# A change to a kernel

A Trainium2 kernel in Tile for eight cores. Each change is traced through the code before it is run; then its result is given, and at the end why.

## The inputs

From the reference program:

~~~python
kernel_name = 'mk_prb_d1_jaxref_r8_732617'
~~~

The reference program's inputs, by name, type and shape, before any split over the cores:

~~~text
L0_attn_x: bfloat16 [4, 1024, 256]
L0_attn_w_qkv: bfloat16 [6144, 256]
L0_attn_w_out: bfloat16 [256, 2048]
L0_ffn_up_kernel: bfloat16 [256, 1024]
L0_ffn_up_bias: bfloat16 [1024]
L0_ffn_down_kernel: bfloat16 [1024, 256]
L0_ffn_down_bias: bfloat16 [256]
~~~

## The kernel

This version passes the check below.

~~~python
import math
import numpy as np
import concourse.bass as bass
import concourse.tile as tile
from concourse import mybir
from concourse.replica_groups import get_cc_xor_peer_info
BF = mybir.dt.bfloat16
F16 = mybir.dt.float16
F32 = mybir.dt.float32
I32 = mybir.dt.int32
U16 = mybir.dt.uint16
ACT = mybir.ActivationFunctionType
ALU = mybir.AluOpType
AX = mybir.AxisListType
S = 1024
D = 256
HD = 128
NH = 8
SCALE = 1.0 / math.sqrt(HD)
SHIFT = 16.0
RCP_MIN, RCP_MAX = 1e-30, 1e18
ORDER = [(h, q) for h in range(5) for q in range(2)] + [(h, q) for q in range(2) for h in range(5, 8)]
def input_shard_spec():
    b = ("core_a", "core_b")
    return {
        "L0_attn_x": (b, None, None),
        "L0_attn_w_out": (None, "hbm"),
        "L0_ffn_up_kernel": (None, "hbm"),
        "L0_ffn_up_bias": ("hbm",),
        "L0_ffn_down_kernel": ("hbm", None),
    }
def _tables():
    inv = 1.0 / 10000.0 ** (np.arange(0, HD, 2, dtype=np.float64) / HD)
    pos = np.arange(S).reshape(128, 8).T.reshape(-1)
    f = np.outer(inv, pos.astype(np.float64))
    cos = np.concatenate([np.cos(f), np.cos(f)], 0)
    sin = np.concatenate([np.sin(f), -np.sin(f)], 0)
    return [a.astype(np.float16) for a in (np.eye(128), cos, sin)]
def kernel(tc, ins, outs):
    nc = tc.nc
    out = outs[0]
    x, wqkv, wout = ins["L0_attn_x"], ins["L0_attn_w_qkv"], ins["L0_attn_w_out"]
    upk, upb = ins["L0_ffn_up_kernel"], ins["L0_ffn_up_bias"]
    dnk, dnb = ins["L0_ffn_down_kernel"], ins["L0_ffn_down_bias"]
    eyeh_d, cos_d, sin_d = [
        nc.inline_tensor(a, name=n) for a, n in zip(_tables(), ("eyeh_c", "cos_c", "sin_c"))
    ]
    from contextlib import ExitStack
    with ExitStack() as st:
        cst = st.enter_context(tc.sbuf_pool(name="cst", bufs=1))
        shr = st.enter_context(tc.sbuf_pool(name="shr", bufs=1))
        work = st.enter_context(tc.sbuf_pool(name="work", bufs=2))
        pps = st.enter_context(tc.sbuf_pool(name="pp", bufs=2))
        ps_s = st.enter_context(tc.psum_pool(name="ps_s", bufs=2))
        ps_o = st.enter_context(tc.psum_pool(name="ps_o", bufs=1))
        ps_m = st.enter_context(tc.psum_pool(name="ps_m", bufs=2))
        V, A, P, G = nc.vector, nc.scalar, nc.tensor, nc.gpsimd
        A.preload_act_table_set("natural_log_exp_and_others")
        x_sb = cst.tile([128, 8, D], BF, name="x_sb")
        xr = x[0].rearrange("(p t) d -> p t d", p=128)
        eyeh = cst.tile([128, 128], F16, name="eyeh")
        cos = cst.tile([128, S], F16, name="cos")
        sin = cst.tile([128, S], F16, name="sin")
        wT = cst.tile([128, 2, 24 * 128], BF, name="wT")
        woT = cst.tile([128, NH, D], BF, name="woT")
        for t in range(0, 8, 2):
            nc.sync.dma_start(out=x_sb[:, t : t + 2], in_=xr[:, t : t + 2])
        nc.scalar.dma_start(out=eyeh[:], in_=eyeh_d[:])
        nc.scalar.dma_start(out=sin[:], in_=sin_d[:])
        nc.scalar.dma_start(out=cos[:], in_=cos_d[:])
        pid = nc.sync.partition_id()
        half = pid % 2
        def load_w(g, a, b):
            nc.sync.dma_start_transpose(
                out=wT[:, :, (g * 8 + a) * 128 : (g * 8 + b) * 128],
                in_=wqkv[bass.ds(half * 1024 + g * 2048 + a * 128, (b - a) * 128), :],
            )
        load_w(1, 0, 1)
        load_w(0, 0, 1)
        load_w(2, 0, 4)
        load_w(1, 1, 4)
        load_w(0, 1, 4)
        load_w(2, 4, 8)
        load_w(1, 4, 8)
        load_w(0, 4, 8)
        nc.sync.dma_start_transpose(out=woT[:], in_=wout[:, :])
        ff = cst.tile([128, 2048], BF, name="ff")
        nc.sync.dma_start(
            out=ff[:, 0:1024].rearrange("p (t n) -> p t n", t=2),
            in_=upk[:, :].rearrange("(t p) n -> p t n", p=128),
        )
        nc.sync.dma_start(
            out=ff[:, 1024:2048].rearrange("p (t n) -> p t n", t=4),
            in_=dnk[:, :].rearrange("(t p) n -> p t n", p=128),
        )
        ub_b = cst.tile([128, 4], BF, name="ub_b")
        with nc.allow_non_contiguous_dma("bias"):
            nc.sync.dma_start(out=ub_b[:], in_=upb[:].rearrange("(t p) -> p t", p=128))
        db_b = cst.tile([128, D], BF, name="db_b")
        nc.sync.dma_start(out=db_b[:], in_=dnb[:].partition_broadcast(128))
        ub = cst.tile([128, 4], F32, name="ub")
        db_h = cst.tile([128, D], F32, name="db_h")
        zero = cst.tile([128, 512], F16, name="zero")
        nc.gpsimd.memset(zero[:], 0.0)
        shift = cst.tile([128, 1], F32, name="shift")
        nc.gpsimd.memset(shift[:], -SHIFT)
        eps = cst.tile([128, 1], F32, name="eps")
        nc.gpsimd.memset(eps[:], 1e-5)
        st.enter_context(
            tc.manual_schedule(
                engines={
                    mybir.EngineType.PE,
                    mybir.EngineType.Activation,
                    mybir.EngineType.DVE,
                    mybir.EngineType.Pool,
                }
            )
        )
        st6 = cst.tile([128, 8, 6], F32, name="st6")
        mv = cst.tile([128, 8, 2], F32, name="mv")
        lnv = cst.tile([128, 8], F32, name="lnv")
        rstd = cst.tile([128, 8], F32, name="rstd")
        nmr = cst.tile([128, 8], F32, name="nmr")
        xn = cst.tile([128, 8, D], F16, name="xn")
        xnT = cst.tile([128, 2, S], F16, name="xnT")
        v_sb = cst.tile([128, 8, NH, 130], F16, name="v_sb")
        G.memset(v_sb[:, :, :, 128:129], 1.0)
        qk = cst.tile([128, 2 * NH, S], F16, name="qk")
        oT = cst.tile([128, NH, S], F16, name="oT")
        rcp = cst.tile([128, NH, 8], F32, name="rcp")
        hT = cst.tile([128, 4, S], BF, name="hT")
        yres = cst.tile([128, 8, D], F32, name="yres")
        ysend = cst.tile([128, 8, D], BF, name="ysend")
        fq = cst.tile([128, 2048], BF, name="fq")
        def ln_stats(t0, n):
            for t in range(t0, t0 + n):
                V.bn_stats(st6[:, t], x_sb[:, t])
        def ln_aggr(t0):
            for t in range(t0, t0 + 4):
                V.bn_aggr(mv[:, t], st6[:, t])
            ln_rstd(t0)
        def ln_rstd(t0):
            sl = slice(t0, t0 + 4)
            A.activation(lnv[:, sl], mv[:, sl, 1], ACT.Ln, bias=eps[:])
            A.activation(rstd[:, sl], lnv[:, sl], ACT.Exp, scale=-0.5)
        def ln_apply(t0):
            sl = slice(t0, t0 + 4)
            V.scalar_tensor_tensor(nmr[:, sl], mv[:, sl, 0], -1.0, rstd[:, sl], ALU.mult, ALU.mult)
            for t in (t0 + 2, t0 + 3):
                A.activation(
                    xn[:, t], x_sb[:, t], ACT.Identity, bias=nmr[:, t : t + 1], scale=rstd[:, t : t + 1]
                )
            for t in (t0, t0 + 1):
                V.tensor_scalar(
                    xn[:, t], x_sb[:, t], mv[:, t, 0:1], rstd[:, t : t + 1], ALU.subtract, ALU.mult
                )
        def warm_up():
            pw = ps_m.tile([128, 512], F32, name="pw", tag="m")
            for _ in range(10):
                P.matmul(pw[:], lhsT=zero[:, 0:128], rhs=zero[:], start=True, stop=True)
        def xn_transpose(t0):
            pt = ps_m.tile([128, 2, 4, 128], F16, name="pt", tag="m")
            for t in range(4):
                for d in range(2):
                    P.transpose(pt[:, d, t], xn[:, t0 + t, d * 128 : (d + 1) * 128], eyeh[:])
            src = pt[:].rearrange("p d t c -> p d (t c)")
            dst = xnT[:, :, t0 * 128 : t0 * 128 + 512]
            A.activation(dst[:, 0], src[:, 0], ACT.Copy)
            V.tensor_copy(dst[:, 1], src[:, 1])
        def residual(t):
            V.scalar_tensor_tensor(yres[:, t], x_sb[:, t], 0.5, db_h[:], ALU.mult, ALU.add)
        def v_proj(g, t):
            pv = ps_m.tile([128, 512], F32, name="pv", tag="m")
            for d in range(2):
                P.matmul(
                    pv[:],
                    lhsT=xnT[:, d, t * 128 : (t + 1) * 128],
                    rhs=wT[:, d, 2048 + g * 512 : 2560 + g * 512],
                    start=d == 0,
                    stop=d == 1,
                )
            dst = v_sb[:, t, g * 4 : g * 4 + 4, 0:128]
            src = pv[:].rearrange("p (h e) -> p h e", h=4)
            if t % 2:
                V.tensor_copy(dst, src)
            else:
                A.activation(dst, src, ACT.Copy)
        raws = {}
        def qk_proj(o, n):
            if o not in raws:
                raws[o] = work.tile([128, S], F16, name="raw", tag="raw")
            pq = ps_m.tile([128, 512], F32, name="pq", tag="m")
            for d in range(2):
                P.matmul(
                    pq[:],
                    lhsT=wT[:, d, o * 128 : (o + 1) * 128],
                    rhs=xnT[:, d, n * 512 : (n + 1) * 512],
                    start=d == 0,
                    stop=d == 1,
                )
            A.activation(raws[o][:, n * 512 : (n + 1) * 512], pq[:], ACT.Copy)
        def rope(o, sl, ce, ae):
            raw = raws[o]
            w = sl.stop - sl.start
            rot = work.tile([128, S], F16, name="rot", tag="rot")
            cs = work.tile([128, S], F16, name="cs", tag="cs")
            V.tensor_tensor(rot[0:64, :w], raw[64:128, sl], sin[64:128, sl], ALU.mult)
            V.tensor_tensor(rot[64:128, :w], raw[0:64, sl], sin[0:64, sl], ALU.mult)
            ce.tensor_tensor(cs[:, :w], raw[:, sl], cos[:, sl], ALU.mult)
            ae.tensor_tensor(qk[:, o, sl], cs[:, :w], rot[:, :w], ALU.add)
        s_of, p_of, o_of = {}, {}, {}
        def unit(i):
            return ORDER[i // 4] + (i % 4,)
        def scores(i):
            scores_mm(i)
            scores_exp(i)
        def scores_mm(i):
            h, qb, p = unit(i)
            if p == 0:
                p_of[h, qb] = pps.tile([128, 8, 512], BF, name="pT", tag="pT")
            s = s_of[i] = ps_s.tile([128, 2, 512], F32, name="s", tag="s")
            for j in range(2):
                kt = 2 * p + j
                P.matmul(
                    s[:, j],
                    lhsT=qk[:, NH + h, kt * 128 : (kt + 1) * 128],
                    rhs=qk[:, h, qb * 512 : (qb + 1) * 512],
                    start=True,
                    stop=True,
                )
        def scores_exp(i):
            h, qb, p = unit(i)
            A.activation(
                p_of[h, qb][:, 2 * p : 2 * p + 2],
                s_of.pop(i)[:],
                ACT.Exp,
                bias=shift[:],
                scale=SCALE,
            )
        def values(i, kts=None):
            h, qb, p = unit(i)
            if p == 0:
                o_of[h, qb] = [
                    ps_o.tile([128, 512], F32, name=f"po{k}", tag=f"po{k}") for k in range(2)
                ]
            for k in range(2):
                values_half(h, qb, k, kts or (2 * p, 2 * p + 1))
                if p == 3:
                    normalize(h, qb, k)
        def values_half(h, qb, k, kts):
            po, pT = o_of[h, qb][k], p_of[h, qb]
            for kt in kts:
                for q in range(2):
                    qt = 2 * k + q
                    P.matmul(
                        po[:, q * 129 : q * 129 + 129],
                        lhsT=pT[:, kt, qt * 128 : (qt + 1) * 128],
                        rhs=v_sb[:, kt, h, 0:129],
                        start=(kt == 0 and q == 0),
                        stop=(kt == 7),
                        skip_group_check=True,
                    )
        on_of = {}
        def normalize(h, qb, k):
            pov = o_of[h, qb][k][:, 0:258].rearrange("p (q e) -> p q e", e=129)
            r = rcp[:, h, qb * 4 + 2 * k : qb * 4 + 2 * k + 2]
            V.reciprocal(r, pov[:, :, 128])
            if k == 0:
                on_of[h, qb] = work.tile([128, 4, 128], F16, name="on", tag="on")
            V.tensor_tensor(
                on_of[h, qb][:, 2 * k : 2 * k + 2],
                pov[:, :, 0:128],
                r.unsqueeze(2).to_broadcast([128, 2, 128]),
                ALU.mult,
            )
        def o_transpose(h, qb, qts=range(4), eng=None):
            if ORDER.index((h, qb)) < 9:
                nc.sync.dma_start_transpose(
                    out=oT[:, h, qb * 512 : (qb + 1) * 512].rearrange("p (a b) -> p a b", a=4),
                    in_=on_of[h, qb][:].rearrange("p a b -> p (a b)"),
                )
                return
            pt = ps_m.tile([128, 4, 128], F16, name="pt", tag="m")
            for qt in qts:
                P.transpose(pt[:, qt], on_of[h, qb][:, qt], eyeh[:])
            a, b = qts[0], qts[-1] + 1
            dst = oT[:, h, qb * 512 + a * 128 : qb * 512 + b * 128]
            src = pt[:, a:b].rearrange("p a b -> p (a b)")
            if eng is A:
                A.activation(dst, src, ACT.Copy)
            else:
                V.tensor_copy(dst, src)
        def quantize_ops():
            T = shr.tile([128, 64, 32], BF, name="qT", offset=0)
            X = shr.tile([128, 64, 32], BF, name="qX", offset=4096)
            B = shr.tile([128, 64, 32], BF, name="qA", offset=8192)
            N = shr.tile([128, 64, 32], BF, name="qN", offset=12288)
            L = shr.tile([128, 64, 32], BF, name="qL", offset=16384)
            am = cst.tile([128, 64], F32, name="am")
            sc = cst.tile([128, 64], F32, name="sc")
            rs = cst.tile([128, 64], F32, name="rs")
            u = lambda ap: ap.bitcast(U16)
            ops = []
            for c in range(4):
                b = slice(16 * c, 16 * c + 16)
                f = slice(512 * c, 512 * c + 512)
                t, x_, a, n, l = T[:, b], X[:, b], B[:, b], N[:, b], L[:, b]
                am_, sc_, rs_ = am[:, b], sc[:, b], rs[:, b]
                bc = lambda ap: ap.unsqueeze(2).to_broadcast([128, 16, 32])
                ops += [
                    lambda t=t, f=f: V.transpose(t.rearrange("p a b -> p (a b)"), ff[:, f]),
                    lambda t=t, am_=am_: V.tensor_reduce(
                        am_, t, AX.X, ALU.max, apply_absolute_value=True
                    ),
                    lambda am_=am_: V.tensor_scalar(am_, am_, 1e-30, None, ALU.max),
                    lambda am_=am_, sc_=sc_: V.tensor_scalar(
                        sc_.bitcast(I32), am_.bitcast(I32), 0x7F800000, None, ALU.bitwise_and
                    ),
                    lambda sc_=sc_: V.tensor_scalar(sc_, sc_, 0.25, None, ALU.mult),
                    lambda sc_=sc_, rs_=rs_: V.reciprocal(rs_, sc_),
                    lambda x_=x_, t=t, rs_=rs_: V.tensor_tensor(x_, t, bc(rs_), ALU.mult),
                    lambda x_=x_, a=a: V.tensor_scalar(u(a), u(x_), 0x7FFF, None, ALU.bitwise_and),
                    lambda n=n, a=a: V.tensor_scalar(u(n), u(a), 32.0, None, ALU.add),
                    lambda n=n: V.tensor_scalar(u(n), u(n), 0x7FC0, None, ALU.bitwise_and),
                    lambda n=n: V.tensor_scalar(n, n, 1.0, 6.0, ALU.max, ALU.min),
                    lambda l=l, a=a: V.tensor_scalar(l, a, 0.25, 0.5, ALU.is_ge, ALU.mult),
                    lambda a=a: V.tensor_scalar(a, a, 0.75, 0.5, ALU.is_ge, ALU.mult),
                    lambda l=l, a=a: V.tensor_tensor(l, l, a, ALU.add),
                    lambda n=n, l=l: V.scalar_tensor_tensor(n, n, -1.0, l, ALU.add, ALU.add),
                    lambda x_=x_: V.tensor_scalar(u(x_), u(x_), 0x8000, None, ALU.bitwise_and),
                    lambda n=n, x_=x_: V.tensor_tensor(u(n), u(n), u(x_), ALU.bitwise_or),
                    lambda t=t, n=n, sc_=sc_: V.tensor_tensor(t, n, bc(sc_), ALU.mult),
                    lambda t=t, f=f: V.transpose(fq[:, f], t.rearrange("p a b -> p (a b)")),
                ]
            return ops
        upq = fq[:, 0:1024].rearrange("p (t n) -> p t n", t=2)
        dnq = fq[:, 1024:2048].rearrange("p (t n) -> p t n", t=4)
        def ffn_up(f, n):
            ph = ps_m.tile([128, 512], F32, name="ph", tag="m")
            for d in range(2):
                P.matmul(
                    ph[:],
                    lhsT=upq[:, d, f * 128 : (f + 1) * 128],
                    rhs=xnT[:, d, n * 512 : (n + 1) * 512],
                    start=d == 0,
                    stop=d == 1,
                )
            A.activation(
                hT[:, f, n * 512 : (n + 1) * 512], ph[:], ACT.Gelu_apprx_tanh, bias=ub[:, f : f + 1]
            )
        def project(t, heads, ffn, dst):
            py = ps_m.tile([128, D], F32, name="py", tag="m")
            ts_ = slice(t * 128, (t + 1) * 128)
            mm = [(hT[:, f, ts_], dnq[:, f]) for f in range(4 if ffn else 0)]
            mm += [(oT[:, h, ts_], woT[:, h]) for h in heads]
            for k, (a, b) in enumerate(mm):
                P.matmul(py[:], lhsT=a, rhs=b, start=k == 0, stop=k == len(mm) - 1)
            V.tensor_tensor(dst[:, t], py[:], yres[:, t], ALU.add)
        def project_last(c):
            ts = (4 + 2 * c, 5 + 2 * c)
            py = ps_s.tile([128, 2, 512], F32, name="s", tag="s")[:, 0]
            for j, t in enumerate(ts):
                P.matmul(
                    py[:, j * D : (j + 1) * D],
                    lhsT=oT[:, 7, t * 128 : (t + 1) * 128],
                    rhs=woT[:, 7],
                    start=True,
                    stop=True,
                )
            sl = slice(ts[0], ts[1] + 1)
            V.tensor_tensor(
                ysend[:, sl], py.rearrange("p (a b) -> p a b", a=2), yres[:, sl], ALU.add
            )
        okf = cst.tile([128, NH, 4], F32, name="okf")
        okb = cst.tile([128, NH, 4], BF, name="okb")
        ones = cst.tile([128, 1], BF, name="ones")
        G.memset(ones[:], 1.0)
        cnt = cst.tile([1, 2], F32, name="cnt")
        cjunk = cst.tile([1, 32], F32, name="cjunk")
        bad = cst.tile([1, 2], I32, name="bad")
        pq_sb = cst.tile([128, S], BF, name="pq_sb")
        pT_sb = cst.tile([128, 8, 128], BF, name="pT_sb")
        eyeb = cst.tile([128, 128], BF, name="eyeb")
        G.tensor_copy(eyeb[:], eyeh[:])
        rmax = cst.tile([128, 1], F32, name="rmax")
        rsum = cst.tile([128, 1], F32, name="rsum")
        on1 = cst.tile([128, 128], F16, name="on1")
        def check_rows(qb):
            r = rcp[:, :, qb * 4 : qb * 4 + 4]
            G.tensor_scalar(okf[:], r, RCP_MIN, None, ALU.is_ge)
            G.tensor_scalar(okb[:], r, RCP_MAX, None, ALU.is_le)
            G.tensor_tensor(okb[:], okb[:], okf[:], ALU.mult)
        def count_rows(qb):
            pm = ps_m.tile([128, 512], F32, name="pm", tag="m")
            P.matmul(
                pm[0:1, 0:32],
                lhsT=ones[:],
                rhs=okb[:].rearrange("p a b -> p (a b)"),
                start=True,
                stop=True,
            )
            A.activation(cjunk[:], pm[0:1, 0:32], ACT.Copy, accum_out=cnt[:, qb : qb + 1])
            G.tensor_scalar(bad[:, qb : qb + 1], cnt[:, qb : qb + 1], 4095.5, None, ALU.is_lt)
        def true_max(qb):
            engines = (
                mybir.EngineType.PE,
                mybir.EngineType.Activation,
                mybir.EngineType.DVE,
            )
            with tc.For_i(0, NH, hint_engines=engines) as h:
                with tc.For_i(0, 4, hint_engines=engines) as qt:
                    true_max_tile(h, qb * 512 + qt * 128)
            if qb == 1:
                for t in range(4, 8):
                    residual(t)
                    project(t, range(NH), True, ysend)
        def true_max_tile(h, q0):
            qf = qk[:].rearrange("p h s -> p (h s)")
            s = ps_s.tile([128, 2, 512], F32, name="s", tag="s")
            for n in range(2):
                P.matmul(
                    s[:, n],
                    lhsT=qf[:, bass.ds(h * S + q0, 128)],
                    rhs=qf[:, bass.ds((h + NH) * S + n * 512, 512)],
                    start=True,
                    stop=True,
                )
            V.tensor_reduce(rmax[:], s[:], AX.XY, ALU.max)
            V.tensor_scalar(rmax[:], rmax[:], -SCALE, None, ALU.mult)
            A.activation(
                pq_sb[:],
                s[:].rearrange("p a b -> p (a b)"),
                ACT.Exp,
                bias=rmax[:],
                scale=SCALE,
                accum_out=rsum[:],
            )
            V.reciprocal(rsum[:], rsum[:])
            pt = ps_m.tile([128, 8, 128], BF, name="ptb", tag="m")
            for kt in range(8):
                P.transpose(pt[:, kt], pq_sb[:, kt * 128 : (kt + 1) * 128], eyeb[:])
            V.tensor_copy(pT_sb[:], pt[:])
            po = ps_m.tile([128, 128], F32, name="pob", tag="m")
            vf = v_sb[:].rearrange("p t h e -> p t (h e)")
            for kt in range(8):
                P.matmul(
                    po[:],
                    lhsT=pT_sb[:, kt],
                    rhs=vf[:, kt, bass.ds(h * 130, 128)],
                    start=kt == 0,
                    stop=kt == 7,
                )
            V.tensor_scalar(on1[:], po[:], rsum[:], None, ALU.mult)
            pt = ps_m.tile([128, 128], F16, name="ptc", tag="m")
            P.transpose(pt[:], on1[:], eyeh[:])
            of = oT[:].rearrange("p h s -> p (h s)")
            V.tensor_copy(of[:, bass.ds(h * S + q0, 128)], pt[:])
        def guard(qb):
            flag = nc.values_load(bad[0:1, qb : qb + 1])
            with tc.If(flag != 0, preferred_fallthrough_block=False):
                true_max(qb)
        spans = [(0, 4), (4, 6), (6, 8)]
        pair, gath = [], []
        for c, (t0, t1) in enumerate(spans):
            n = (t1 - t0) * D
            pair.append(cst.tile([128, n], BF, name=f"pair{c}"))
            gath.append(cst.tile([128, 4, n], BF, name=f"gath{c}"))
        osum = cst.tile([128, 8, D], BF, name="osum")
        outv = out[:].rearrange("b (p t) d -> p b t d", p=128)
        groups = [list(range(8))]
        def route(arm, r, to):
            me = arm.logical - arm.logical % 8 + r
            return get_cc_xor_peer_info(me, r ^ to, node_id_4=arm.node_id_4)
        def arrivals(arm, senders, to):
            return sum(bin(route(arm, k, to).peer_dma_mask).count("1") for k in senders)
        def send(cc, arm, c, to, dst, src, sem):
            via = route(arm, arm.logical % 8, to)
            cc.remote_dma(
                dst,
                src,
                remote_sem=sem,
                pid=via.peer_pid,
                routing_id=via.peer_routing_id,
                dma_engine_mask=via.peer_dma_mask,
            )
        def flat(t, c):
            return t[:, spans[c][0] : spans[c][1]].rearrange("p a b -> p (a b)")
        def hop1(cc, chunks):
            for arm in tc.SwitchCoreId([mybir.EngineType.Pool], n=128):
                r = arm.logical % 8
                if r % 2:
                    for c in chunks:
                        send(cc, arm, c, r - 1, pair[c][:], flat(ysend, c), cc.sems[c])
                else:
                    cc.wait_entry_barrier(synchronizes=[])
                    for c in chunks:
                        cc.wait_inc(cc.sems[c], arrivals(arm, [r + 1], r), acquire=[pair[c][:]])
        def add_pair(c):
            V.tensor_tensor(flat(osum, c), flat(ysend, c), pair[c][:], ALU.add)
        def hop2(cc, chunks):
            for arm in tc.SwitchCoreId([mybir.EngineType.Pool], n=128):
                r = arm.logical % 8
                if r == 0:
                    for c in chunks:
                        n = arrivals(arm, (2, 4, 6), 0)
                        cc.wait_inc(cc.sems[3 + c], n, acquire=[gath[c][:]])
                elif r % 2 == 0:
                    for c in chunks:
                        send(cc, arm, c, 0, gath[c][:, r // 2], flat(osum, c), cc.sems[3 + c])
        def store(c):
            t0, t1 = spans[c]
            nc.scalar.dma_start(out=outv[:, 0, t0:t1], in_=osum[:, t0:t1])
            nc.sync.dma_start(
                out=outv[:, 1:4, t0:t1],
                in_=gath[c][:, 1:4].rearrange("p b (t d) -> p b t d", d=D),
            )
        warm_up()
        ln_stats(0, 4)
        ln_aggr(0)
        ln_stats(4, 2)
        ln_apply(0)
        ln_stats(6, 2)
        xn_transpose(0)
        ln_aggr(4)
        qk_proj(NH, 0)
        qk_proj(0, 0)
        ln_apply(4)
        rope(NH, slice(0, 512), V, V)
        xn_transpose(4)
        rope(0, slice(0, 512), G, V)
        qk_proj(NH, 1)
        rope(NH, slice(512, 1024), V, V)
        v_proj(0, 0)
        scores(0)
        v_proj(0, 2)
        scores(1)
        qk_proj(0, 1)
        v_proj(0, 1)
        rope(0, slice(512, 1024), V, V)
        v_proj(0, 3)
        fill = {i: [] for i in range(64)}
        late = {i: [] for i in range(64)}
        fill[1] += [lambda: v_proj(0, 4), lambda: v_proj(0, 5)]
        fill[2] += [lambda: v_proj(0, 6), lambda: v_proj(0, 7)]
        for h, s0 in ((1, 0), (2, 4), (3, 10), (4, 16), (5, 22), (6, 28), (7, 34)):
            for k, o in enumerate((NH + h, h)):
                for n in range(2):
                    fill[s0 + 2 * k + n] += [lambda o=o, n=n: qk_proj(o, n)]
                late[s0 + 2 * k + 1] += [
                    lambda o=o, e=V if h == 1 else G: rope(o, slice(0, S), e, e)
                ]
        for t, i in enumerate((8, 9, 14, 15, 20, 21, 26, 27)):
            fill[i] += [lambda t=t: v_proj(1, t)]
        for u in range(15):
            h, qb = ORDER[u]
            fill[4 * u + 5] += [lambda h=h, qb=qb: o_transpose(h, qb)]
        for t in range(8):
            late[39 + t // 2] += [lambda t=t: residual(t)]
        qops = quantize_ops()
        i = 4
        while qops:
            for _ in range(1 if i % 6 in (1, 5) and i < 38 else 2):
                if qops:
                    late[i] += [qops.pop(0)]
            i += 1
        for t, i in ((4, 56), (5, 57), (6, 59), (7, 60)):
            fill[i] += [lambda t=t: project(t, [], True, yres)]
        for t in range(4):
            fill[(52, 53, 54, 54)[t] + 1] += [lambda t=t: project(t, range(NH), True, ysend)]
        for t, i in ((4, 61), (5, 62), (6, 62), (7, 63)):
            fill[i] += [lambda t=t: project(t, range(4, 7), False, yres)]
        late[2] += [
            lambda: G.tensor_copy(ub[:], ub_b[:]),
            lambda: G.tensor_scalar(db_h[:], db_b[:], 0.5, None, ALU.mult),
        ]
        late[40] += [lambda t=t: G.memset(t[:], 0.0) for t in pair + gath]
        cc = []
        def open_exchange():
            cc.append(
                st.enter_context(
                    tc.collective(
                        replica_groups=groups, shared_outs=[e[:] for e in pair + gath], sems=6
                    )
                )
            )
        late[49] += [open_exchange]
        late[51] += [lambda: check_rows(0)]
        fill[52] += [lambda: count_rows(0)]
        fill[53] = [lambda: o_transpose(7, 0), lambda: guard(0), lambda: project(0, range(NH), True, ysend)]
        late[55] += [lambda: hop1(cc[0], [0])]
        late[58] += [lambda: add_pair(0), lambda: hop2(cc[0], [0])]
        late[61] += [lambda: store(0)]
        W = 44
        for i in range(64):
            if i == W:
                ffn_up(0, 0)
                ffn_up(1, 0)
                values(W)
                values(W + 1)
                scores_mm(W + 2)
                scores_mm(W + 3)
                for k in range(2, 8):
                    ffn_up(k % 4, k // 4)
                for t in range(4, 8):
                    project(t, range(4), False, yres)
                scores_exp(W + 2)
                scores_exp(W + 3)
                for f in fill[W] + fill[W + 1] + late[W] + late[W + 1]:
                    f()
                continue
            if i == W + 1:
                continue
            for f in fill[i]:
                f()
            if i + 2 < 64:
                scores(i + 2)
            if i < 62:
                values(i)
            elif i == 62:
                values_half(7, 1, 0, (4, 5))
            else:
                values_half(7, 1, 0, (6, 7))
                normalize(7, 1, 0)
                values_half(7, 1, 1, range(4, 8))
                normalize(7, 1, 1)
            for f in late[i]:
                f()
        check_rows(1)
        o_transpose(7, 1, range(0, 2), A)
        project_last(0)
        o_transpose(7, 1, range(2, 4), A)
        count_rows(1)
        project_last(1)
        guard(1)
        hop1(cc[0], [1, 2])
        add_pair(1)
        add_pair(2)
        hop2(cc[0], [1, 2])
        store(1)
        store(2)
~~~

## The check

Each version is built for the chip and then run in the instruction-level simulator with its race detector on. The run must end, and the outputs must be finite and agree with the reference within bounds. A version can fail by a data race, a semaphore race, a deadlock, NaN or inf, wrong values, a read of memory that it has not written, or a refusal by the build. The simulator fills memory that was never written with NaN and refuses most reads of bytes that still belong to an earlier tile. Tile gives a tile its slot at its first write; tiles of one tag take their slots in the order in which the code first writes them, while other ready work may be reordered; a deadlock over slots is found when the kernel is built.

## Change 1, to the kernel above

~~~diff
--- before.py
+++ after.py
@@ -19,7 +19,11 @@
 SCALE = 1.0 / math.sqrt(HD)
 SHIFT = 16.0
 RCP_MIN, RCP_MAX = 1e-30, 1e18
-ORDER = [(h, q) for h in range(5) for q in range(2)] + [(h, q) for q in range(2) for h in range(5, 8)]
+SPANS = [(0, 4), (4, 6), (6, 8)]
+UNITS = [(h, t, 4) for h in range(5) for t in (0, 4)] + [
+    (h, a, b - a) for a, b in SPANS for h in range(5, 8)
+]
+SLOTS = [(u, p) for u, (_, _, n) in enumerate(UNITS) for p in range(n)]
 def input_shard_spec():
     b = ("core_a", "core_b")
     return {
@@ -63,8 +67,8 @@
         sin = cst.tile([128, S], F16, name="sin")
         wT = cst.tile([128, 2, 24 * 128], BF, name="wT")
         woT = cst.tile([128, NH, D], BF, name="woT")
-        for t in range(0, 8, 2):
-            nc.sync.dma_start(out=x_sb[:, t : t + 2], in_=xr[:, t : t + 2])
+        for t, q in ((0, nc.sync), (2, nc.scalar), (4, nc.sync), (6, nc.scalar)):
+            q.dma_start(out=x_sb[:, t : t + 2], in_=xr[:, t : t + 2])
         nc.scalar.dma_start(out=eyeh[:], in_=eyeh_d[:])
         nc.scalar.dma_start(out=sin[:], in_=sin_d[:])
         nc.scalar.dma_start(out=cos[:], in_=cos_d[:])
@@ -154,9 +158,9 @@
                 V.tensor_scalar(
                     xn[:, t], x_sb[:, t], mv[:, t, 0:1], rstd[:, t : t + 1], ALU.subtract, ALU.mult
                 )
-        def warm_up():
-            pw = ps_m.tile([128, 512], F32, name="pw", tag="m")
-            for _ in range(10):
+        pw = ps_o.tile([128, 512], F32, name="pw", tag="po1")
+        def keep_warm(n):
+            for _ in range(n):
                 P.matmul(pw[:], lhsT=zero[:, 0:128], rhs=zero[:], start=True, stop=True)
         def xn_transpose(t0):
             pt = ps_m.tile([128, 2, 4, 128], F16, name="pt", tag="m")
@@ -208,94 +212,129 @@
             V.tensor_tensor(rot[64:128, :w], raw[0:64, sl], sin[0:64, sl], ALU.mult)
             ce.tensor_tensor(cs[:, :w], raw[:, sl], cos[:, sl], ALU.mult)
             ae.tensor_tensor(qk[:, o, sl], cs[:, :w], rot[:, :w], ALU.add)
-        s_of, p_of, o_of = {}, {}, {}
+        s_of, p_of, o_of, on_of = {}, {}, {}, {}
+        o7 = cst.tile([128, 4, 128], BF, name="o7")
         def unit(i):
-            return ORDER[i // 4] + (i % 4,)
+            u, p = SLOTS[i]
+            h, t0, n = UNITS[u]
+            return u, h, t0, n, p
+        def direct(u):
+            return UNITS[u][0] == 7 and UNITS[u][1] >= 4
         def scores(i):
             scores_mm(i)
             scores_exp(i)
         def scores_mm(i):
-            h, qb, p = unit(i)
+            u, h, t0, n, p = unit(i)
             if p == 0:
-                p_of[h, qb] = pps.tile([128, 8, 512], BF, name="pT", tag="pT")
-            s = s_of[i] = ps_s.tile([128, 2, 512], F32, name="s", tag="s")
-            for j in range(2):
-                kt = 2 * p + j
-                P.matmul(
-                    s[:, j],
+                p_of[u] = pps.tile([128, 4096], BF, name="pT", tag="pT")
+            s = s_of[i] = ps_s.tile([128, 1024], F32, name="s", tag="s")
+            w = n * 128
+            for j in range(8 // n):
+                kt = 8 // n * p + j
+                P.matmul(
+                    s[:, j * w : (j + 1) * w],
                     lhsT=qk[:, NH + h, kt * 128 : (kt + 1) * 128],
-                    rhs=qk[:, h, qb * 512 : (qb + 1) * 512],
+                    rhs=qk[:, h, t0 * 128 : t0 * 128 + w],
                     start=True,
                     stop=True,
                 )
         def scores_exp(i):
-            h, qb, p = unit(i)
+            u, h, t0, n, p = unit(i)
             A.activation(
-                p_of[h, qb][:, 2 * p : 2 * p + 2],
+                p_of[u][:, p * 1024 : (p + 1) * 1024],
                 s_of.pop(i)[:],
                 ACT.Exp,
                 bias=shift[:],
                 scale=SCALE,
             )
-        def values(i, kts=None):
-            h, qb, p = unit(i)
+        def values(i):
+            u, h, t0, n, p = unit(i)
             if p == 0:
-                o_of[h, qb] = [
-                    ps_o.tile([128, 512], F32, name=f"po{k}", tag=f"po{k}") for k in range(2)
+                o_of[u] = [
+                    ps_o.tile([128, 512], F32, name=f"po{k}", tag=f"po{k}")
+                    for k in ((0, 1) if n == 4 else (u % 2,))
                 ]
-            for k in range(2):
-                values_half(h, qb, k, kts or (2 * p, 2 * p + 1))
-                if p == 3:
-                    normalize(h, qb, k)
-        def values_half(h, qb, k, kts):
-            po, pT = o_of[h, qb][k], p_of[h, qb]
+            kts = range(8 // n * p, 8 // n * (p + 1))
+            if direct(u):
+                values_direct(u, kts)
+                return
+            for k in range(n // 2):
+                values_half(u, k, kts)
+                if p == n - 1:
+                    normalize(u, k)
+        def values_half(u, k, kts):
+            po, pT = o_of[u][k], p_of[u]
+            h, _, n = UNITS[u]
             for kt in kts:
                 for q in range(2):
-                    qt = 2 * k + q
+                    c = (kt * n + 2 * k + q) * 128
                     P.matmul(
                         po[:, q * 129 : q * 129 + 129],
-                        lhsT=pT[:, kt, qt * 128 : (qt + 1) * 128],
+                        lhsT=pT[:, c : c + 128],
                         rhs=v_sb[:, kt, h, 0:129],
                         start=(kt == 0 and q == 0),
                         stop=(kt == 7),
                         skip_group_check=True,
                     )
-        on_of = {}
-        def normalize(h, qb, k):
-            pov = o_of[h, qb][k][:, 0:258].rearrange("p (q e) -> p q e", e=129)
-            r = rcp[:, h, qb * 4 + 2 * k : qb * 4 + 2 * k + 2]
+        def values_direct(u, kts):
+            po, pT = o_of[u][0], p_of[u]
+            h, _, n = UNITS[u]
+            w = n * 128
+            for kt in kts:
+                P.matmul(
+                    po[:, 0:w],
+                    lhsT=v_sb[:, kt, h, 0:128],
+                    rhs=pT[:, kt * w : (kt + 1) * w],
+                    start=kt == 0,
+                    stop=kt == 7,
+                    skip_group_check=True,
+                )
+            for kt in kts:
+                for q in range(n):
+                    P.matmul(
+                        po[:, w + q : w + q + 1],
+                        lhsT=pT[:, kt * w + q * 128 : kt * w + q * 128 + 128],
+                        rhs=v_sb[:, kt, h, 128:129],
+                        start=False,
+                        stop=kt == 7,
+                        skip_group_check=True,
+                    )
+        def evict_direct(u):
+            _, t0, n = UNITS[u]
+            po = o_of[u][0]
+            h = n // 2
+            src = po[:, 0 : n * 128].rearrange("p (a b) -> p a b", b=128)
+            A.activation(o7[:, t0 - 4 : t0 - 4 + h], src[:, 0:h], ACT.Copy)
+            V.tensor_copy(o7[:, t0 - 4 + h : t0 - 4 + n], src[:, h:n])
+            V.reciprocal(rcp[:, 7, t0 : t0 + n], po[:, n * 128 : n * 128 + n])
+        def normalize(u, k):
+            h, t0, _ = UNITS[u]
+            pov = o_of[u][k][:, 0:258].rearrange("p (q e) -> p q e", e=129)
+            r = rcp[:, h, t0 + 2 * k : t0 + 2 * k + 2]
             V.reciprocal(r, pov[:, :, 128])
             if k == 0:
-                on_of[h, qb] = work.tile([128, 4, 128], F16, name="on", tag="on")
+                on_of[u] = work.tile([128, 4, 128], F16, name="on", tag="on")
             V.tensor_tensor(
-                on_of[h, qb][:, 2 * k : 2 * k + 2],
+                on_of[u][:, 2 * k : 2 * k + 2],
                 pov[:, :, 0:128],
                 r.unsqueeze(2).to_broadcast([128, 2, 128]),
                 ALU.mult,
             )
-        def o_transpose(h, qb, qts=range(4), eng=None):
-            if ORDER.index((h, qb)) < 9:
+        def o_transpose(u):
+            h, t0, n = UNITS[u]
+            dst = oT[:, h, t0 * 128 : (t0 + n) * 128]
+            if u < 9:
                 nc.sync.dma_start_transpose(
-                    out=oT[:, h, qb * 512 : (qb + 1) * 512].rearrange("p (a b) -> p a b", a=4),
-                    in_=on_of[h, qb][:].rearrange("p a b -> p (a b)"),
+                    out=dst.rearrange("p (a b) -> p a b", a=4),
+                    in_=on_of[u][:].rearrange("p a b -> p (a b)"),
                 )
                 return
             pt = ps_m.tile([128, 4, 128], F16, name="pt", tag="m")
-            for qt in qts:
-                P.transpose(pt[:, qt], on_of[h, qb][:, qt], eyeh[:])
-            a, b = qts[0], qts[-1] + 1
-            dst = oT[:, h, qb * 512 + a * 128 : qb * 512 + b * 128]
-            src = pt[:, a:b].rearrange("p a b -> p (a b)")
-            if eng is A:
-                A.activation(dst, src, ACT.Copy)
-            else:
-                V.tensor_copy(dst, src)
+            for q in range(n):
+                P.transpose(pt[:, q], on_of[u][:, q], eyeh[:])
+            A.activation(dst, pt[:, 0:n].rearrange("p a b -> p (a b)"), ACT.Copy)
         def quantize_ops():
-            T = shr.tile([128, 64, 32], BF, name="qT", offset=0)
-            X = shr.tile([128, 64, 32], BF, name="qX", offset=4096)
-            B = shr.tile([128, 64, 32], BF, name="qA", offset=8192)
-            N = shr.tile([128, 64, 32], BF, name="qN", offset=12288)
-            L = shr.tile([128, 64, 32], BF, name="qL", offset=16384)
+            T, X, B, N, L = [shr.tile([128, 32, 32], BF, name=f"q{k}") for k in "TXANL"]
             am = cst.tile([128, 64], F32, name="am")
             sc = cst.tile([128, 64], F32, name="sc")
             rs = cst.tile([128, 64], F32, name="rs")
@@ -304,7 +343,8 @@
             for c in range(4):
                 b = slice(16 * c, 16 * c + 16)
                 f = slice(512 * c, 512 * c + 512)
-                t, x_, a, n, l = T[:, b], X[:, b], B[:, b], N[:, b], L[:, b]
+                b2 = slice(16 * (c % 2), 16 * (c % 2) + 16)
+                t, x_, a, n, l = T[:, b2], X[:, b2], B[:, b2], N[:, b2], L[:, b2]
                 am_, sc_, rs_ = am[:, b], sc[:, b], rs[:, b]
                 bc = lambda ap: ap.unsqueeze(2).to_broadcast([128, 16, 32])
                 ops += [
@@ -357,27 +397,35 @@
                 P.matmul(py[:], lhsT=a, rhs=b, start=k == 0, stop=k == len(mm) - 1)
             V.tensor_tensor(dst[:, t], py[:], yres[:, t], ALU.add)
         def project_last(c):
-            ts = (4 + 2 * c, 5 + 2 * c)
-            py = ps_s.tile([128, 2, 512], F32, name="s", tag="s")[:, 0]
-            for j, t in enumerate(ts):
+            t0, t1 = SPANS[c]
+            py = ps_m.tile([128, 512], F32, name="py", tag="m")
+            for t in range(t0, t1):
+                j = t - t0
                 P.matmul(
                     py[:, j * D : (j + 1) * D],
-                    lhsT=oT[:, 7, t * 128 : (t + 1) * 128],
+                    lhsT=o7[:, t - 4],
                     rhs=woT[:, 7],
                     start=True,
                     stop=True,
                 )
-            sl = slice(ts[0], ts[1] + 1)
-            V.tensor_tensor(
-                ysend[:, sl], py.rearrange("p (a b) -> p a b", a=2), yres[:, sl], ALU.add
-            )
+            for t in range(t0, t1):
+                j = t - t0
+                V.scalar_tensor_tensor(
+                    ysend[:, t],
+                    py[:, j * D : (j + 1) * D],
+                    rcp[:, 7, t : t + 1],
+                    yres[:, t],
+                    ALU.mult,
+                    ALU.add,
+                )
         okf = cst.tile([128, NH, 4], F32, name="okf")
         okb = cst.tile([128, NH, 4], BF, name="okb")
         ones = cst.tile([128, 1], BF, name="ones")
         G.memset(ones[:], 1.0)
-        cnt = cst.tile([1, 2], F32, name="cnt")
+        full = cst.tile([1, 1], F32, name="full")
+        G.memset(full[:], -128.0)
+        bad = cst.tile([1, 4], F32, name="bad")
         cjunk = cst.tile([1, 32], F32, name="cjunk")
-        bad = cst.tile([1, 2], I32, name="bad")
         pq_sb = cst.tile([128, S], BF, name="pq_sb")
         pT_sb = cst.tile([128, 8, 128], BF, name="pT_sb")
         eyeb = cst.tile([128, 128], BF, name="eyeb")
@@ -385,38 +433,41 @@
         rmax = cst.tile([128, 1], F32, name="rmax")
         rsum = cst.tile([128, 1], F32, name="rsum")
         on1 = cst.tile([128, 128], F16, name="on1")
-        def check_rows(qb):
-            r = rcp[:, :, qb * 4 : qb * 4 + 4]
-            G.tensor_scalar(okf[:], r, RCP_MIN, None, ALU.is_ge)
-            G.tensor_scalar(okb[:], r, RCP_MAX, None, ALU.is_le)
-            G.tensor_tensor(okb[:], okb[:], okf[:], ALU.mult)
-        def count_rows(qb):
+        def check_rows(c):
+            t0, t1 = SPANS[c]
+            r = rcp[:, :, t0:t1]
+            f, o = okf[:, :, 0 : t1 - t0], okb[:, :, 0 : t1 - t0]
+            V.tensor_scalar(f, r, RCP_MIN, None, ALU.is_ge)
+            V.scalar_tensor_tensor(o, r, RCP_MAX, f, ALU.is_le, ALU.mult)
+        def count_rows(c):
+            t0, t1 = SPANS[c]
+            w = (t1 - t0) * NH
             pm = ps_m.tile([128, 512], F32, name="pm", tag="m")
-            P.matmul(
-                pm[0:1, 0:32],
-                lhsT=ones[:],
-                rhs=okb[:].rearrange("p a b -> p (a b)"),
-                start=True,
-                stop=True,
-            )
-            A.activation(cjunk[:], pm[0:1, 0:32], ACT.Copy, accum_out=cnt[:, qb : qb + 1])
-            G.tensor_scalar(bad[:, qb : qb + 1], cnt[:, qb : qb + 1], 4095.5, None, ALU.is_lt)
-        def true_max(qb):
+            P.matmul(pm[0:1, 0:w], lhsT=ones[:], rhs=okb[:, :, 0 : t1 - t0], start=True, stop=True)
+            A.activation(
+                cjunk[:, 0:w],
+                pm[0:1, 0:w],
+                ACT.Identity,
+                bias=full[:],
+                accum_out=bad[:, c : c + 1],
+            )
+        def true_max(c):
+            t0, t1 = SPANS[c]
             engines = (
                 mybir.EngineType.PE,
                 mybir.EngineType.Activation,
                 mybir.EngineType.DVE,
             )
             with tc.For_i(0, NH, hint_engines=engines) as h:
-                with tc.For_i(0, 4, hint_engines=engines) as qt:
-                    true_max_tile(h, qb * 512 + qt * 128)
-            if qb == 1:
-                for t in range(4, 8):
+                with tc.For_i(0, t1 - t0, hint_engines=engines) as qt:
+                    true_max_tile(h, t0 * 128 + qt * 128)
+            if c:
+                for t in range(t0, t1):
                     residual(t)
                     project(t, range(NH), True, ysend)
         def true_max_tile(h, q0):
             qf = qk[:].rearrange("p h s -> p (h s)")
-            s = ps_s.tile([128, 2, 512], F32, name="s", tag="s")
+            s = ps_s.tile([128, 1024], F32, name="s", tag="s").rearrange("p (a b) -> p a b", a=2)
             for n in range(2):
                 P.matmul(
                     s[:, n],
@@ -455,13 +506,12 @@
             P.transpose(pt[:], on1[:], eyeh[:])
             of = oT[:].rearrange("p h s -> p (h s)")
             V.tensor_copy(of[:, bass.ds(h * S + q0, 128)], pt[:])
-        def guard(qb):
-            flag = nc.values_load(bad[0:1, qb : qb + 1])
+        def guard(c):
+            flag = nc.values_load(bad[0:1, c : c + 1].bitcast(I32))
             with tc.If(flag != 0, preferred_fallthrough_block=False):
-                true_max(qb)
-        spans = [(0, 4), (4, 6), (6, 8)]
+                true_max(c)
         pair, gath = [], []
-        for c, (t0, t1) in enumerate(spans):
+        for c, (t0, t1) in enumerate(SPANS):
             n = (t1 - t0) * D
             pair.append(cst.tile([128, n], BF, name=f"pair{c}"))
             gath.append(cst.tile([128, 4, n], BF, name=f"gath{c}"))
@@ -484,7 +534,7 @@
                 dma_engine_mask=via.peer_dma_mask,
             )
         def flat(t, c):
-            return t[:, spans[c][0] : spans[c][1]].rearrange("p a b -> p (a b)")
+            return t[:, SPANS[c][0] : SPANS[c][1]].rearrange("p a b -> p (a b)")
         def hop1(cc, chunks):
             for arm in tc.SwitchCoreId([mybir.EngineType.Pool], n=128):
                 r = arm.logical % 8
@@ -508,25 +558,28 @@
                     for c in chunks:
                         send(cc, arm, c, 0, gath[c][:, r // 2], flat(osum, c), cc.sems[3 + c])
         def store(c):
-            t0, t1 = spans[c]
+            t0, t1 = SPANS[c]
             nc.scalar.dma_start(out=outv[:, 0, t0:t1], in_=osum[:, t0:t1])
             nc.sync.dma_start(
                 out=outv[:, 1:4, t0:t1],
                 in_=gath[c][:, 1:4].rearrange("p b (t d) -> p b t d", d=D),
             )
-        warm_up()
+        keep_warm(10)
         ln_stats(0, 4)
         ln_aggr(0)
         ln_stats(4, 2)
         ln_apply(0)
         ln_stats(6, 2)
         xn_transpose(0)
+        keep_warm(3)
         ln_aggr(4)
         qk_proj(NH, 0)
         qk_proj(0, 0)
         ln_apply(4)
         rope(NH, slice(0, 512), V, V)
+        keep_warm(3)
         xn_transpose(4)
+        keep_warm(3)
         rope(0, slice(0, 512), G, V)
         qk_proj(NH, 1)
         rope(NH, slice(512, 1024), V, V)
@@ -551,11 +604,12 @@
                 ]
         for t, i in enumerate((8, 9, 14, 15, 20, 21, 26, 27)):
             fill[i] += [lambda t=t: v_proj(1, t)]
-        for u in range(15):
-            h, qb = ORDER[u]
-            fill[4 * u + 5] += [lambda h=h, qb=qb: o_transpose(h, qb)]
-        for t in range(8):
-            late[39 + t // 2] += [lambda t=t: residual(t)]
+        ends = [max(i for i, (v, _) in enumerate(SLOTS) if v == u) for u in range(len(UNITS))]
+        for u in range(len(UNITS)):
+            if not direct(u):
+                fill[ends[u] + 2] += [lambda u=u: o_transpose(u)]
+        for t in range(4):
+            late[47 + t] += [lambda t=t: residual(t)]
         qops = quantize_ops()
         i = 4
         while qops:
@@ -563,12 +617,6 @@
                 if qops:
                     late[i] += [qops.pop(0)]
             i += 1
-        for t, i in ((4, 56), (5, 57), (6, 59), (7, 60)):
-            fill[i] += [lambda t=t: project(t, [], True, yres)]
-        for t in range(4):
-            fill[(52, 53, 54, 54)[t] + 1] += [lambda t=t: project(t, range(NH), True, ysend)]
-        for t, i in ((4, 61), (5, 62), (6, 62), (7, 63)):
-            fill[i] += [lambda t=t: project(t, range(4, 7), False, yres)]
         late[2] += [
             lambda: G.tensor_copy(ub[:], ub_b[:]),
             lambda: G.tensor_scalar(db_h[:], db_b[:], 0.5, None, ALU.mult),
@@ -583,13 +631,29 @@
                     )
                 )
             )
+        def ffn_down(t):
+            project(t, [], True, yres)
+        def heads46(t):
+            project(t, range(4, 7), False, yres)
+        def head_all(t):
+            project(t, range(NH), True, ysend)
         late[49] += [open_exchange]
         late[51] += [lambda: check_rows(0)]
-        fill[52] += [lambda: count_rows(0)]
-        fill[53] = [lambda: o_transpose(7, 0), lambda: guard(0), lambda: project(0, range(NH), True, ysend)]
-        late[55] += [lambda: hop1(cc[0], [0])]
-        late[58] += [lambda: add_pair(0), lambda: hop2(cc[0], [0])]
-        late[61] += [lambda: store(0)]
+        fill[52] += [lambda: ffn_down(4)]
+        fill[53] += [lambda: count_rows(0), lambda: ffn_down(5)]
+        fill[54] += [lambda: ffn_down(6)]
+        fill[55] += [lambda: guard(0), lambda: head_all(0)]
+        fill[56] += [lambda: head_all(1)]
+        fill[57] += [lambda: head_all(2)]
+        fill[58] += [lambda: head_all(3)]
+        late[57] += [lambda: evict_direct(15), lambda: check_rows(1)]
+        late[58] += [lambda: hop1(cc[0], [0])]
+        fill[59] += [lambda: heads46(4), lambda: heads46(5), lambda: count_rows(1)]
+        fill[60] += [lambda: project_last(1), lambda: ffn_down(7)]
+        late[60] += [lambda: add_pair(0), lambda: hop2(cc[0], [0])]
+        fill[61] += [lambda: guard(1)]
+        late[61] += [lambda: hop1(cc[0], [1])]
+        late[63] += [lambda: evict_direct(18), lambda: heads46(6)]
         W = 44
         for i in range(64):
             if i == W:
@@ -599,6 +663,8 @@
                 values(W + 1)
                 scores_mm(W + 2)
                 scores_mm(W + 3)
+                for t in range(4, 8):
+                    residual(t)
                 for k in range(2, 8):
                     ffn_up(k % 4, k // 4)
                 for t in range(4, 8):
@@ -614,27 +680,19 @@
                 f()
             if i + 2 < 64:
                 scores(i + 2)
-            if i < 62:
-                values(i)
-            elif i == 62:
-                values_half(7, 1, 0, (4, 5))
-            else:
-                values_half(7, 1, 0, (6, 7))
-                normalize(7, 1, 0)
-                values_half(7, 1, 1, range(4, 8))
-                normalize(7, 1, 1)
+            values(i)
             for f in late[i]:
                 f()
-        check_rows(1)
-        o_transpose(7, 1, range(0, 2), A)
-        project_last(0)
-        o_transpose(7, 1, range(2, 4), A)
-        count_rows(1)
-        project_last(1)
-        guard(1)
-        hop1(cc[0], [1, 2])
+        check_rows(2)
+        heads46(7)
+        project_last(2)
+        count_rows(2)
         add_pair(1)
+        hop2(cc[0], [1])
+        guard(2)
+        hop1(cc[0], [2])
+        store(0)
+        store(1)
         add_pair(2)
-        hop2(cc[0], [1, 2])
-        store(1)
+        hop2(cc[0], [2])
         store(2)
~~~

### Trace

1. The hunks in diff order.
 - `ORDER` becomes `SPANS`, `UNITS`, `SLOTS`.
 - The `x_sb` loads alternate between the sync and scalar queues.
 - `pw` moves from PSUM tag `m` to `po1`; `keep_warm` is called four times.
 - `pT` and `s` tiles become flat; units of two query tiles are added.
 - Head 7 of tiles 4 to 7 takes a new path: `values_direct`, `evict_direct`, `o7`, and a rewritten `project_last`.
 - `o_transpose` always evicts on ACT.
 - The quantize scratch halves and is reused between chunks.
 - `check_rows` moves to DVE; `count_rows` writes `bad` as F32 through ACT.
 - Guards and hops run per span, and fill/late slots are replanned.

2. Slot numbering. `range(5)` times two gives units 0 to 9, slots 0 to 39. Units 10, 11, 12 are heads 5, 6, 7 at t0=0, slots 40 to 51. Units 13, 14, 15 (t0=4, n=2) take 52 to 57; units 16, 17, 18 (t0=6) take 58 to 63. The total is 64, matching the loop and the dictionaries. `ends[u]+2` peaks at 63 for unit 17, so no key is out of range.

3. Score layout. For n=4, w=512 and j runs over 2; for n=2, w=256 and j over 4. Slot 53 (unit 13, p=1) has kt 4 to 7 at `s` columns 0, 256, 512, 768, none crossing a 512-column bank. Exp puts them at `pT` columns 1024 to 2047, so kt=4 begins at 4·256=1024. `values_half` reads `(kt*n + 2*k + q)*128` = 1024 for kt=4, q=0. Two `start=True` matmuls now share a bank; does the second harm the first? The PSUM page of the Trainium skill says that flag clears bits, not data, and each product is one matmul. The data stays.

4. PSUM space and `po` slots. `s` uses 2×2 banks, `po0` and `po1` one each, `m` two: eight. `pw` holds the `po1` slot until its last `keep_warm(3)`, which precedes `values(0)`, the first writer of the next `po1` tile on the same engine. Short units use `u % 2`: 13 po1, 14 po0, 15 po1, 16 po0, 17 po1, 18 po0. Unit 15 is read by `evict_direct(15)` at late[57], before unit 17 first writes at slot 60. Unit 16 is normalized at 59, before unit 18 at 62. No cycle of slot waits appears.

5. `pT` has two buffers. At i=54 `scores(56)` opens unit 15 while unit 14 is live; unit 13 was last read by `values(53)`. At i=56 unit 16 opens after unit 14 ended at 55. Each wait points backwards in code order.

6. Are the denominator columns of `values_direct` accumulated onto stale data, since they all say `start=False`? At kt=0 the matmul to `po[:, 0:w]` is issued first with `start=True`; it clears the written bits of the whole bank over all 128 partitions. Columns 256 and 257 then find clear bits and overwrite; kt 1 to 7 add. The four numerator matmuls with kt 0 to 3 all precede the denominators, and only kt=0 carries start. Correct.

7. Orientation of the direct path. `lhsT=v_sb[:, kt, h, 0:128]`, `rhs=pT` gives [e, token], the shape of an `oT` tile. The denominator has tokens on partitions, so `rcp[:, 7, t]` is per token. `project_last` uses `lhsT=o7[:, t - 4]`, giving tokens on partitions, then `py*rcp + yres`. `o7` columns 0 and 1 come from unit 15, and 2 and 3 from unit 18: all written before reads at fill[60] and after the loop. The unnormalized bf16 has fp32's range. ACT and DVE both read this `po` bank; Tile serializes them.

8. Does every contribution reach `ysend`? Residuals 0 to 3 run at late[47..50], before `head_all` at 55 to 58. Residuals 4 to 7 run in the W block just before the heads 0..3 projections. Tile 4: `ffn_down` 52, `heads46` 59, `project_last(1)` 60. Its head 5 transpose is fill[55] and head 6 is fill[57]. Tile 6: ffn 54, `heads46` late[63], after transposes at 61 and 63. Tile 7: ffn 60, `heads46` after the loop. `head_all(0)` follows unit 12's transpose at fill[53]. Each is counted once.

9. `o_transpose` for n=2 reads only `on[:, 0:2]`, exactly what `normalize` wrote with k=0. Unit 13's `on`, written at 53, is read at 55; two buffers suffice.

10. Quantize scratch: chunk 2 reuses chunk 0's half. All operations are on DVE, listed chunk after chunk, and Tile tracks the write-after-read. Scratch falls from 20 KiB to 10 KiB per partition while `o7` adds 1 KiB, so space shrinks.

11. Row check. `check_rows(0)` at late[51] follows unit 12's normalize. `check_rows(1)` follows `evict_direct(15)`, and `check_rows(2)` follows `evict_direct(18)`, so `rcp` is complete for each span. Each good column counts 128; Identity with bias -128 gives +0.0, and the accumulated sum is +0.0, whose integer bits are 0. A bad row gives nonzero bits. `okb` is reused at late[57] after the matmul of fill[53]. The rhs `okb[:, :, 0:2]` is [128, 8, 2] against a [1, 16] output: 16 elements each, dimensions unequal. Whether the builder compares dimensions or counts is not printed; the Trainium skill does not say.

12. Fallback. `true_max(1)` rewrites `oT` for every head of tiles 4 and 5, including head 7, then residual and projection into `ysend`, before `hop1(cc[0], [1])` at late[61]. `guard(2)` precedes `hop1(cc[0], [2])`.

13. Exchange. Chunk c uses `sems[c]` and `sems[3+c]` once each. Pool order on every core is hop1[0], hop2[0], hop1[1], hop2[1], hop1[2], hop2[2]. A root waiting in hop2[1] needs cores 2, 4, 6 past hop1[1], which needs the sends of the odd cores, whose arm holds no `wait_inc`. No cycle. `wait_entry_barrier` is now issued three times on a receiver instead of two; its body is not printed. Buffers `pair` and `gath` are zeroed at late[40], before the collective opens at 49. `store(0)` and `store(1)` follow hop2[0] and hop2[1]; `store(2)` comes last.

14. Weighing. No fault was found. The riskiest new access is the `start=False` denominator in the shared bank, closed by `start=kt == 0` on the first of the four numerator matmuls issued before it. What remains open is the builder's view of the 3-D rhs and the third barrier wait. The forecast is that the version passes.

Verdict before the run: it passes the check (chance of passing: 82 in 100).

### Result

The version passed the check.

## Why change 1 passed

A near version read memory that it had not written, or went out of bounds:

~~~text
concourse.bass_interp.WorkerFailure: Worker process crashed during simulation: 8 (exit code 1)
Worker 8 raised RuntimeError: Attempt to read data for sbuf tensor oT_167 (id: 29) accessed memory that's uninitialized
~~~

From that version to this one:

~~~diff
--- before.py
+++ after.py
@@ -654,5 +654,5 @@
         fill[61] += [lambda: guard(1)]
         late[61] += [lambda: hop1(cc[0], [1])]
-        late[62] += [lambda: heads46(6)]
+        late[63] += [lambda: evict_direct(18), lambda: heads46(6)]
         W = 44
         for i in range(64):
@@ -684,5 +684,4 @@
             for f in late[i]:
                 f()
-        evict_direct(18)
         check_rows(2)
         heads46(7)
~~~

The place that could most easily have broken is `heads46(6)`, that is `project(6, range(4, 7), False, yres)`. It reads columns 768 to 895 of `oT` for heads 4, 5 and 6. Head 6 of tiles 6 and 7 is unit 17, slots 60 and 61. `fill[ends[u] + 2]` therefore puts its `o_transpose`, the only normal-path writer of those columns, at `fill[63]`. The loop runs `fill[i]`, then scores and values, then `late[i]`. So `late[63] += [lambda: evict_direct(18), lambda: heads46(6)]` comes after that write. Unit 16 (head 5) was transposed at `fill[61]` and unit 9 (head 4) at `fill[41]`.

The near version had `late[62] += [lambda: heads46(6)]`. At slot 62 head 6 of tile 6 was not yet transposed, so the read stood before its writer in code order, and a dependency tracker has no earlier write to wait for. Its message says that data of `oT_167` "accessed memory that's uninitialized". It names no instruction pair, but `heads46(6)` is the only reader of `oT` that the shown hunks move, and the other moved call, `evict_direct(18)`, touches only `po`, `o7` and `rcp`; so the place is head 6 of tile 6. The deciding rule, that a read must follow its write in code order, comes from the code and the message.

On a chip. No chip run of this version is shown, and a pass in the simulator leaves that open.

The trace in hindsight. Step 8 decided it: `heads46` at late[63] "after transposes at 61 and 63", and the recount gives unit 16 at 61 and unit 17 at 63. It met the near version's fault line, though step 14 ranked the denominator columns as riskier. Step 13 is false in "A root waiting in hop2[1]": `cc.wait_inc` there only declares a count and holds no engine; later accesses of `gath[1]`, such as `store(1)`, wait. Its conclusion of no cycle stands. The run settles for the simulator the doubts of steps 11 and 13, on the [128, 8, 2] rhs and the third barrier call. Whether the fallback of step 12 ran is not shown.

To carry over. When a replanned schedule moves a projection between numbered slots, compute the slot of every transpose that feeds it, and check that each write precedes the read within the loop's fill-then-late order.
